# Batched cross-attention with a skip projection and a 4-bit-quantised feed-forward layer

A Trainium2 kernel in raw Bass, and a series of changes to it. Each change is traced through the code, then its result is given.

The kernel pipelines batches over five engine queues, each with a `run_in` prologue (the vector engine's is printed only in part) and a `step(t)` that works on several batches at once. TensorE forms keys, values, scores, attention output and the feed-forward product, in eight PSUM tensors; many of the operands are split into high and low parts. ScalarE centres, exponentiates and makes the high parts; VectorE takes statistics, maxima, reciprocals and most low parts; Pool normalises probabilities, takes inverse deviations and writes the output sums. The sync queue loads inputs, turns the probabilities and the normalised rows, and stores results. Explicit semaphore counts, usually the batch number plus one, order the engines and, together with each queue's own order, protect buffers reused modulo 2, 3 or 4.

## The inputs

The reference program's inputs, by name, type and shape:

~~~text
x: float32 [32, 128, 1024]
ctx_1024: float32 [32, 128, 256]
L0_xattn_Wq: float32 [128, 128]
L0_xattn_Wk: float32 [128, 128]
L0_xattn_Wv: float32 [128, 128]
L0_xattn_Wskip: float32 [128, 128]
L0_ffn_qweight: int32 [512, 1024]
L0_ffn_scales: float32 [1024, 1]
L0_ffn_zeros: float32 [1024, 1]
L0_ffn_bias: float32 [1024]
~~~

## The kernel

This version passes the check below. Parts that the changes do not touch are left out, as marked.

~~~python
import numpy as np
import concourse.bass as bass
from concourse import mybir
from contextlib import ExitStack
F32 = mybir.dt.float32
F32R = mybir.dt.float32r
F16 = mybir.dt.float16
BF16 = mybir.dt.bfloat16
I32 = mybir.dt.int32
ALU = mybir.AluOpType
ACT = mybir.ActivationFunctionType
AX = mybir.AxisListType
def xattn_ffn_program(nc, x, ctx_in, wq, wk, wv, wskip, qweight, scales, zeros, bias, out):
    B, C, N = x.shape
    M = ctx_in.shape[2]
    OUT = qweight.shape[1]
    P = nc.NUM_PARTITIONS
    HALF = 512
    HALVES = N // HALF
    NT = N // P
    MT = M // P
    CHUNKS = 4
    TPC = NT // CHUNKS
    KT = N // P
    QT = qweight.shape[0] // P
    ZT = OUT // P
    EPS = 1e-5
    XN_SCALE = 1024.0
    P_SCALE = 2.0 ** 14
    V_TOP = 2.0 ** 15
    TINY = 1e-10
    SM_SCALE = 1.0 / float(np.sqrt(np.float32(C)))
    ZERO, SCALE, RECIP, QUOT, SPLIT, PRODS, REM, TMP, WORK, TERMS = 0, 1, 2, 3, 4, 8, 12, 13, 14, 16
    PARTS, ROWS = 3, 16
    ROUND = float(2 ** 23)
    es = ExitStack()
    with es:
        def sb(name, shape, dt=F32):
            return es.enter_context(nc.sbuf_tensor("sb_" + name, shape, dt))
        def pb(name, shape, dt=F32):
            return es.enter_context(nc.psum_tensor("ps_" + name, shape, dt))
        def sem(name):
            return es.enter_context(nc.semaphore("s_" + name))
        def sems(name, n):
            return [sem(f"{name}{k}") for k in range(n)]
        wq_sb, wk_sb, wv_sb, wskip_sb = (sb(n, [C, C]) for n in ("wq", "wk", "wv", "wskip"))
        KEY, VAL, SKIP = range(3)
# ... lines 48 to 81 left out
        xnt_hi, xnt_lo = sb("xnt_hi", [P, 2, KT, P], F16), sb("xnt_lo", [P, 2, KT + 1, P], F16)
        prod = sb("prod", [P, HALVES, HALF])
        o_sb = sb("o", [P, 2, OUT])
        st1, st2 = (sb(n, [P, HALVES, 6]) for n in ("st1", "st2"))
        mv1, mv2 = (sb(n, [P, 2]) for n in ("mv1", "mv2"))
        rstd1 = sb("rstd1", [P, 2])
        ve1, ve2, rstd2, nb2, rs2 = (sb(n, [P, 1]) for n in ("ve1", "ve2", "rstd2", "nb2", "rs2"))
        ps_e = [pb(f"e{k}", [P, TPC, M]) for k in range(2)]
        ps_o = [pb(f"o{k}", [P, HALF]) for k in range(HALVES)]
        ps_kv = pb("kv", [P, 2 * M])
        ps_y = [pb(f"y{k}", [P, HALF]) for k in range(HALVES)]
        ps_m = pb("m", [P, HALF])
        x_loaded, ctx_loaded, stored = sems("x_loaded", 4), sems("ctx_loaded", 2), sems("stored", 2)
        wkq_loaded, wvs_loaded = sem("wkq_loaded"), sem("wvs_loaded")
        q_loaded, row_loaded, zs_loaded = sems("q_loaded", QT), sem("row_loaded"), sem("zs_loaded")
        ident_made, ident_zero = sem("ident_made"), sem("ident_zero")
        w_step, w_scaled, proj_done, proj_kept = sem("w_step"), sem("w_scaled"), sem("proj_done"), sem("proj_kept")
        key_done, key_kept, k0_done, xchi0_done, xclo0_done = (sem(n) for n in ("key", "key_kept", "k0", "xchi0", "xclo0"))
        k1_done, recip_done = sem("k1"), sem("recip")
        khi_done, klo_done = sem("khi"), sem("klo")
        nib_done, wf_done, zp_step = sem("nib_done"), sem("wf_done"), sem("zp_step")
        src_done, rows_turned, rows_done, seed_made = sem("src"), sem("rows_turned"), sem("rows"), sem("seed_made")
        st1_done, mv1_done, ve1_done, rstd1_done = (sem(n) for n in ("st1", "mv1", "ve1", "rstd1"))
        xc_done, xchi_done, xclo_done = (sem(n) for n in ("xc", "xchi", "xclo"))
        amax_done, kv_done, t_step, kvhi_done, kvlo_done = (sem(n) for n in ("amax", "kv", "t_step", "kvhi", "kvlo"))
        scores_done, max_done, exp_done = sems("scores", CHUNKS), sems("max", CHUNKS), sems("exp", CHUNKS)
        rsum_done, norm_done = sems("rsum", CHUNKS), sems("norm", CHUNKS)
        phi_done, plo_done, pt_loaded = sems("phi", HALVES), sems("plo", HALVES), sems("pt_loaded", HALVES)
        attn_done, x1_done = sems("attn", HALVES), sems("x1", HALVES)
        st2_done, mv2_done, ve2_done, rstd2_done = (sem(n) for n in ("st2", "mv2", "ve2", "rstd2"))
        nb2_done, xn_done, xnhi_done, xnlo_done = (sem(n) for n in ("nb2", "xn", "xnhi", "xnlo"))
        last_lo_done, last_hi_loaded = sem("last_lo"), sem("last_hi_loaded")
        rs_step, rs_done = sem("rs_step"), sem("rs")
        xnt_loaded = sems("xnt_loaded", 2)
        y_done, prod_done, out_done = sems("y", HALVES), sems("prod", HALVES), sems("out", HALVES)
        def ran(b, back=0):
            return 0 <= b - back < B
        def nth(k, slots, per=16):
            return (k // slots + 1) * per
        def run_steps(step, first):
            for t in range(first, B + 3):
                step(t)
        block = es.enter_context(nc.Block())
        @block.sync
        def _(sp):
            def load_x(k):
                sp.dma_start(x_sb[:, k % 4, :], x[k, :, :]).then_inc(x_loaded[k % 4], 16)
            def load_ctx(k):
                sp.dma_start(ctx_sb[:, k % 2, :], ctx_in[k, :, :]).then_inc(ctx_loaded[k % 2], 16)
# ... lines 131 to 165 left out
            def step(t):
                b, a, c = t, t - 1, t - 3
                if ran(c):
                    for h in range(HALVES):
                        cols = slice(h * HALF, (h + 1) * HALF)
                        sp.wait_ge(out_done[h], c + 1)
                        sp.dma_start(out[c, :, cols], o_sb[:, c % 2, cols]).then_inc(stored[c % 2], 16)
                if ran(t + 3):
                    sp.wait_ge(kv_done, t + 2)
                    load_ctx(t + 3)
                    sp.wait_ge(x1_done[1], a + 1)
                    load_x(t + 3)
                if ran(b):
                    turn_probs(b, 0)
                    turn_probs(b, 1)
                if ran(a):
                    turn_xn(a)
            def run_in():
                sp.wait_ge(kv_done, 1)
                load_ctx(2)
                load_x(3)
                turn_probs(0, 0)
                turn_probs(0, 1)
                sp.wait_ge(kv_done, 2)
                load_ctx(3)
                turn_probs(1, 0)
                sp.wait_ge(kv_done, 3)
                load_ctx(4)
                sp.wait_ge(x1_done[1], 1)
                load_x(4)
                turn_probs(1, 1)
                turn_xn(0)
# ... lines 198 to 202 left out
        def _(pool):
# ... lines 204 to 216 left out
            def write_out(c, h):
                pool.wait_ge(prod_done[h], c + 1)
                if ran(c, 2) and h == 0:
                    pool.wait_ge(stored[c % 2], nth(c - 2, 2, 32))
                cols = slice(h * HALF, (h + 1) * HALF)
                pool.tensor_tensor(o_sb[:, c % 2, cols], prod[:, h, :], x1[:, c % 3, cols],
                                   ALU.add).then_inc(out_done[h], 1)
            def normalise(b, j):
                pool.wait_ge(rsum_done[j], b + 1)
                for t in range(TPC):
                    last = pool.tensor_scalar(prob[:, j, t, :], prob[:, j, t, :], rsum[:, j, t:t + 1], P_SCALE,
                                              ALU.mult, ALU.mult)
                last.then_inc(norm_done[j], 1)
            def inverse_std1(m):
                pool.wait_ge(ve1_done, m + 1)
                if ran(m, 2):
                    pool.wait_ge(kvlo_done, m - 1)
                pool.tensor_tensor(rstd1[:, m % 2:m % 2 + 1], ve1[:, :], neg_half[:, :],
                                   ALU.pow).then_inc(rstd1_done, 1)
            def centred_lo(n, h):
                if h == 0:
                    pool.wait_ge(xchi_done, n)
                cols = slice(h * HALF, (h + 1) * HALF)
                last = pool.tensor_tensor(xc_lo[:, n % 3, cols], xc[:, cols], xc_hi[:, n % 3, cols].bitcast(F32),
                                          ALU.subtract)
                if h == HALVES - 1:
                    last.then_inc(xclo_done, 1)
            def inverse_std2(a):
                pool.wait_ge(ve2_done, a + 1)
                if ran(a, 1):
                    pool.wait_ge(xn_done, a)
                pool.tensor_tensor(rstd2[:, :], ve2[:, :], neg_half[:, :], ALU.pow).then_inc(rstd2_done, 1)
                pool.wait_ge(rstd2_done, a + 1)
                pool.tensor_scalar(nb2[:, :], mv2[:, 0:1], rstd2[:, :], -1.0, ALU.mult,
                                   ALU.mult).then_inc(nb2_done, 1)
            def split_row_sum(a):
                part = xn_lo[:, KT, :].bitcast(BF16)
                pool.wait_ge(xn_done, a + 1)
                if a == 0:
                    pool.wait_ge(seed_made, 4)
                else:
                    pool.wait_ge(xnt_loaded[(a - 1) % 2], nth(a - 1, 2, 32))
                pool.tensor_copy(part[:, 0:3], rs2[:, 0:1].broadcast_to((P, 3))).then_inc(rs_step, 1)
                pool.wait_ge(rs_step, 3 * a + 1)
                pool.tensor_tensor(rs_rest[:, :], rs2[:, :], part[:, 0:1], ALU.subtract).then_inc(rs_step, 1)
                pool.wait_ge(rs_step, 3 * a + 2)
                pool.tensor_copy(part[:, 3:5], rs_rest[:, 0:1].broadcast_to((P, 2))).then_inc(rs_step, 1)
                pool.wait_ge(rs_step, 3 * a + 3)
                pool.tensor_tensor(part[:, 5:6], rs_rest[:, :], part[:, 3:4], ALU.subtract).then_inc(rs_done, 1)
            def xn_low(a):
                pool.wait_ge(xnhi_done, a + 1)
                for k in (0, KT // 2) if a < B - 1 else (0,):
                    last = pool.tensor_tensor(xn_lo[:, k:k + KT // 2, :], xn[:, k:k + KT // 2, :],
                                              xn_hi[:, k:k + KT // 2, :], ALU.subtract)
                last.then_inc(xnlo_done, 1)
            zp_count = [0]
            def link(ins):
                zp_count[0] += 1
                ins.then_inc(zp_step, 1)
                pool.wait_ge(zp_step, zp_count[0])
            def zp(k, n=1):
                return zp_sb[:, k:k + n, :]
            def split(hi, lo, v, tmp):
                link(pool.tensor_scalar(tmp, v, 4097.0, None, ALU.mult))
                link(pool.tensor_tensor(hi, tmp, v, ALU.subtract))
                link(pool.tensor_tensor(hi, tmp, hi, ALU.subtract))
                link(pool.tensor_tensor(lo, v, hi, ALU.subtract))
            def zero_point_quotient():
                pool.wait_ge(zs_loaded, 48)
                split(zp(SPLIT + 2), zp(SPLIT + 3), zp(SCALE), zp(TMP))
                pool.wait_ge(recip_done, 1)
                link(pool.tensor_tensor(zp(QUOT), zp(ZERO), zp(RECIP), ALU.mult))
                split(zp(SPLIT), zp(SPLIT + 1), zp(QUOT), zp(TMP))
# ... lines 290 to 320 left out
            def run_in():
                inverse_std1(0)
                zero_point_quotient()
                inverse_std1(1)
                normalise(0, 0)
                normalise(0, 1)
                centred_lo(1, 0)
                normalise(0, 2)
                centred_lo(1, 1)
                normalise(0, 3)
                zero_point_remainder()
                inverse_std1(2)
                normalise(1, 0)
                centred_lo(2, 0)
                normalise(1, 1)
                centred_lo(2, 1)
                zero_point_rounding()
                inverse_std1(3)
                normalise(1, 2)
                normalise(1, 3)
                inverse_std2(0)
                seed_sources()
                split_row_sum(0)
                xn_low(0)
            def step(t):
                m, n, b, a, q, c = t + 2, t + 1, t, t - 1, t - 2, t - 3
                if 0 <= c < B - 1:
                    write_out(c, 1)
                if ran(b):
                    normalise(b, 0)
                if ran(m):
                    inverse_std1(m)
                if ran(n):
                    centred_lo(n, 0)
                if ran(b):
                    normalise(b, 1)
                    normalise(b, 2)
                if ran(n):
                    centred_lo(n, 1)
                if ran(a):
                    inverse_std2(a)
                if ran(b):
                    normalise(b, 3)
                if ran(q) and a < B - 1:
                    write_out(q, 0)
                if ran(a):
                    split_row_sum(a)
                    xn_low(a)
                if ran(q) and a >= B - 1:
                    write_out(q, 0)
# ... lines 371 to 373 left out
        def _(act):
# ... lines 375 to 377 left out
                act.dma_start(dst, src.rearrange("a (p t) -> (a p) t", t=ZT)).then_inc(zs_loaded, 16)
            def keep_projections():
                act.wait_ge(proj_done, 2)
                for k in (VAL, SKIP):
                    act.activation(proj[:, k, :], ps_m[:, (k - VAL) * C:(k - VAL + 1) * C], ACT.Copy,
                                   scale=(1.0, -1.0)[k - VAL]).then_inc(proj_kept, 1)
            def centre(n):
                act.wait_ge(mv1_done, n + 1)
                if ran(n, 1):
                    act.wait_ge(xclo_done, n)
                act.activation(xc[:, :], x_sb[:, n % 4, :], ACT.Identity, bias=mv1[:, 0:1],
                               scale=-1.0).then_inc(xc_done, 1)
            def centred_hi(n):
                act.wait_ge(xc_done, n + 1)
                if ran(n, 3):
                    act.wait_ge(attn_done[1], n - 2)
                act.activation(xc_hi[:, n % 3, :], xc[:, :], ACT.Copy).then_inc(xchi_done, 1)
            def first_centred_hi(h):
                cols = slice(h * HALF, (h + 1) * HALF)
                act.wait_ge(xc_done, 1)
                act.activation(xc_hi[:, 0, cols], xc[:, cols], ACT.Copy).then_inc(xchi0_done, 1)
            def keys_hi(n):
                if n == 0:
                    act.wait_ge(k0_done, 1)
                    act.wait_ge(rstd1_done, 1)
                    act.activation(k_hi[:, 0, :], ps_o[1][:, 0:M], ACT.Copy,
                                   scale=rstd1[:, 0:1]).then_inc(khi_done, 1)
                    return
                if n == 1:
                    act.wait_ge(k1_done, 1)
                else:
                    act.wait_ge(kv_done, n + 1)
                act.wait_ge(rstd1_done, n + 1)
                if ran(n, 2):
                    act.wait_ge(scores_done[3], n - 1)
                act.activation(k_hi[:, n % 2, :], (ps_y[0] if n == 1 else ps_kv)[:, 0:M], ACT.Copy,
                               scale=rstd1[:, n % 2:n % 2 + 1]).then_inc(khi_done, 1)
            def values_hi(n):
                act.wait_ge(t_step, 4 * (n + 1))
                act.wait_ge(kv_done, n + 1)
                if ran(n, 3):
                    act.wait_ge(attn_done[1], n - 2)
                act.activation(wsk_hi[:, n % 3, :], proj[:, SKIP, :], ACT.Copy, scale=sk_scale[:, :])
                act.activation(v_hi[:, n % 3, :], ps_kv[:, M:2 * M], ACT.Copy,
                               scale=v_scale[:, :]).then_inc(kvhi_done, 1)
            def exps(b, j):
                act.wait_ge(max_done[j], b + 1)
                if ran(b, 1):
                    act.wait_ge(plo_done[j // 2], b)
                for t in range(TPC):
                    done = act.activation(prob[:, j, t, :], ps_e[j % 2][:, t, :], ACT.Exp,
                                          bias=neg_max[:, j, t:t + 1], accum_out=esum[:, j, t:t + 1])
                done.then_inc(exp_done[j], 1)
            def probs_hi(b, h):
                act.wait_ge(norm_done[2 * h], b + 1)
                act.wait_ge(norm_done[2 * h + 1], b + 1)
                if ran(b, 1):
                    act.wait_ge(pt_loaded[h], 32 * b)
                act.activation(p_hi[:, h, :, :].rearrange("n k (t m) -> n k t m", m=P),
                               prob[:, 2 * h:2 * h + 2, :, :].rearrange("n j t (k m) -> n k (j t) m", m=P),
                               ACT.Copy).then_inc(phi_done[h], 1)
            def apply_norm2(a):
                act.wait_ge(nb2_done, a + 1)
                if ran(a, 1):
                    act.wait_ge(xnlo_done, a)
                    act.wait_ge(rs_done, a)
                act.activation(xn[:, :, :].rearrange("c (t e) r -> c t e r", e=2),
                               x1[:, a % 3, :].rearrange("c (t r e) -> c t e r", e=2, r=P),
                               ACT.Identity, bias=nb2[:, :], scale=rstd2[:, :],
                               accum_out=rs2[:, :]).then_inc(xn_done, 1)
            def xn_high(a):
                act.wait_ge(xn_done, a + 1)
                if ran(a, 1):
                    act.wait_ge(xnt_loaded[(a - 1) % 2], nth(a - 1, 2, 32))
                act.activation(xn_hi[:, :, :], xn[:, :, :], ACT.Copy).then_inc(xnhi_done, 1)
            def unpack(k):
                act.wait_ge(nib_done, k + 1)
                act.activation(wf[:, 2 * k, :], nib_sb[:, k % 2, :], ACT.Copy, scale=1.0 / XN_SCALE)
                act.activation(wf[:, 2 * k + 1, :], q_sb[:, k, :], ACT.Copy,
                               scale=1.0 / XN_SCALE).then_inc(wf_done, 1)
            def run_in():
                centre(0)
                first_centred_hi(0)
                keys_hi(0)
                first_centred_hi(1)
                keep_projections()
                centre(1)
                exps(0, 0)
                exps(0, 1)
                centred_hi(1)
                exps(0, 2)
                probs_hi(0, 0)
                exps(0, 3)
                keys_hi(1)
                values_hi(0)
                probs_hi(0, 1)
                centre(2)
                exps(1, 0)
                centred_hi(2)
                exps(1, 1)
                values_hi(1)
                unpack(0)
                exps(1, 2)
                probs_hi(1, 0)
                exps(1, 3)
                unpack(1)
                keys_hi(2)
                values_hi(2)
                probs_hi(1, 1)
                apply_norm2(0)
                xn_high(0)
            def step(t):
                n, b, a = t + 1, t, t - 1
                if ran(n):
                    centre(n)
                if ran(b):
                    exps(b, 0)
                if ran(n):
                    keys_hi(n)
                    values_hi(n)
                    centred_hi(n)
                if ran(b):
                    exps(b, 1)
                if t == 2:
                    unpack(2)
                if ran(b):
                    exps(b, 2)
                    probs_hi(b, 0)
                if t == 2:
                    unpack(3)
                if ran(b):
                    exps(b, 3)
                if ran(a):
                    apply_norm2(a)
                if ran(b):
                    probs_hi(b, 1)
                if ran(a):
                    xn_high(a)
# ... lines 516 to 518 left out
        def _(dve):
            def scale_weights():
# ... lines 521 to 526 left out
                dve.reciprocal(rw[:, :], wmax[:, :]).then_inc(w_step, 1)
                dve.tensor_scalar(w_inv[:, :], wmax[:, :], 1.0 / P_SCALE, None, ALU.mult).then_inc(w_step, 1)
                dve.wait_ge(w_step, 4)
                for w in (wv_sb, wskip_sb):
                    dve.tensor_scalar(w[:, :], w[:, :], rw[:, :], None, ALU.mult).then_inc(w_scaled, 1)
            def stats1(m, h):
                if h == 0:
                    dve.wait_ge(x_loaded[m % 4], nth(m, 4))
                last = dve.bn_stats(st1[:, h, :], x_sb[:, m % 4, h * HALF:(h + 1) * HALF])
                if h == HALVES - 1:
                    last.then_inc(st1_done, 1)
            def aggregate1(m):
                dve.wait_ge(st1_done, m + 1)
                if ran(m, 1):
                    dve.wait_ge(xc_done, m)
                dve.bn_aggr(mv1[:, :], st1[:, :, :]).then_inc(mv1_done, 1)
            def variance1(m):
                dve.wait_ge(mv1_done, m + 1)
                if ran(m, 1):
                    dve.wait_ge(rstd1_done, m)
                dve.tensor_scalar(ve1[:, :], mv1[:, 1:2], EPS, 1.0, ALU.add, ALU.mult).then_inc(ve1_done, 1)
            def context_max(m):
                dve.wait_ge(ctx_loaded[m % 2], nth(m, 2))
                if ran(m, 2):
                    dve.wait_ge(kv_done, m - 1)
                dve.tensor_reduce(amax[:, m % 2:m % 2 + 1], ctx_sb[:, m % 2, :], AX.X, ALU.max,
                                  apply_absolute_value=True).then_inc(amax_done, 1)
            def value_scale(n):
                dve.wait_ge(kv_done, n + 1)
                dve.tensor_scalar(t_scale[:, :], ps_m[:, HALF - 1:HALF], TINY, 1.0 / V_TOP, ALU.max,
                                  ALU.mult).then_inc(t_step, 1)
                dve.wait_ge(t_step, 4 * n + 1)
                dve.reciprocal(v_scale[:, :], t_scale[:, :]).then_inc(t_step, 1)
                dve.tensor_scalar(o_scale[:, n % 3:n % 3 + 1], t_scale[:, :], w_inv[:, :], None,
                                  ALU.mult).then_inc(t_step, 1)
                dve.wait_ge(t_step, 4 * n + 3)
                dve.wait_ge(rstd1_done, n + 1)
                dve.tensor_scalar(sk_scale[:, :], v_scale[:, :], rstd1[:, n % 2:n % 2 + 1], P_SCALE, ALU.mult,
                                  ALU.mult).then_inc(t_step, 1)
            def keep_key():
                dve.wait_ge(key_done, 1)
                dve.tensor_scalar(proj[:, KEY, :], ps_o[0][:, 0:C], -SM_SCALE, None, ALU.mult).then_inc(key_kept, 1)
            def first_centred_lo(h):
                cols = slice(h * HALF, (h + 1) * HALF)
                dve.wait_ge(xchi0_done, h + 1)
                done = dve.tensor_tensor(xc_lo[:, 0, cols], xc[:, cols], xc_hi[:, 0, cols].bitcast(F32), ALU.subtract)
                done.then_inc((xclo0_done, xclo_done)[h], 1)
            def keys_lo(n):
                src = (ps_o[1], ps_y[0], ps_kv)[min(n, 2)]
                if n == 2:
                    dve.wait_ge(kvhi_done, 3)
                dve.wait_ge(khi_done, n + 1)
                dve.scalar_tensor_tensor(k_lo[:, n % 2, :], src[:, 0:M], rstd1[:, n % 2:n % 2 + 1],
                                         k_hi[:, n % 2, :].bitcast(F32), ALU.mult, ALU.subtract).then_inc(klo_done, 1)
            def values_lo(n):
                dve.wait_ge(kvhi_done, n + 1)
                dve.scalar_tensor_tensor(wsk_lo[:, n % 3, :], proj[:, SKIP, :], sk_scale[:, :],
                                         wsk_hi[:, n % 3, :].bitcast(F32), ALU.mult, ALU.subtract)
                dve.scalar_tensor_tensor(v_lo[:, n % 3, :], ps_kv[:, M:2 * M], v_scale[:, :],
                                         v_hi[:, n % 3, :], ALU.mult, ALU.subtract).then_inc(kvlo_done, 1)
            def row_max(b, j):
                dve.wait_ge(scores_done[j], b + 1)
                dve.tensor_reduce(neg_max[:, j, :], ps_e[j % 2][:, :, :], AX.X, ALU.max,
                                  negate=True).then_inc(max_done[j], 1)
            def invert(b, j):
                dve.wait_ge(exp_done[j], b + 1)
                dve.reciprocal(rsum[:, j, :], esum[:, j, :]).then_inc(rsum_done[j], 1)
            def probs_lo(b, h):
                dve.wait_ge(phi_done[h], b + 1)
                dve.tensor_tensor(p_lo[:, h, :, :].rearrange("n k (t m) -> n k t m", m=P),
                                  prob[:, 2 * h:2 * h + 2, :, :].rearrange("n j t (k m) -> n k (j t) m", m=P),
                                  p_hi[:, h, :, :].rearrange("n k (t m) -> n k t m", m=P),
                                  ALU.subtract).then_inc(plo_done[h], 1)
            def residual(a, h):
                cols = slice(h * HALF, (h + 1) * HALF)
                dve.wait_ge(attn_done[h], a + 1)
                if ran(a, 3) and h == 0:
                    dve.wait_ge(out_done[1], a - 2)
                dve.scalar_tensor_tensor(x1[:, a % 3, cols], ps_o[h][:, :], o_scale[:, a % 3:a % 3 + 1],
                                         x_sb[:, a % 4, cols], ALU.mult, ALU.add).then_inc(x1_done[h], 1)
            def stats2(a, h):
                dve.wait_ge(x1_done[h], a + 1)
                last = dve.bn_stats(st2[:, h, :], x1[:, a % 3, h * HALF:(h + 1) * HALF])
                if h == HALVES - 1:
                    last.then_inc(st2_done, 1)
            def aggregate2(a):
                dve.wait_ge(st2_done, a + 1)
                if ran(a, 1):
                    dve.wait_ge(nb2_done, a)
                dve.bn_aggr(mv2[:, :], st2[:, :, :]).then_inc(mv2_done, 1)
                dve.wait_ge(mv2_done, a + 1)
                dve.tensor_scalar(ve2[:, :], mv2[:, 1:2], EPS, XN_SCALE ** -2, ALU.add,
                                  ALU.mult).then_inc(ve2_done, 1)
            def scale_product(q, h):
                dve.wait_ge(y_done[h], q + 1)
                if ran(q, 1):
                    dve.wait_ge(out_done[h], q)
                elif h == 0:
                    dve.wait_ge(row_loaded, 16)
                dve.tensor_tensor(prod[:, h, :], ps_y[h][:, :], scale_row[:, h * HALF:(h + 1) * HALF],
                                  ALU.mult).then_inc(prod_done[h], 1)
            def last_low():
                dve.wait_ge(xnhi_done, B)
                dve.tensor_tensor(xn_lo[:, KT // 2:KT, :], xn[:, KT // 2:, :], xn_hi[:, KT // 2:, :],
                                  ALU.subtract).then_inc(last_lo_done, 1)
            def last_out():
                cols = slice(HALF, 2 * HALF)
                dve.wait_ge(prod_done[1], B)
                dve.wait_ge(stored[(B - 1) % 2], nth(B - 3, 2, 32))
                dve.tensor_tensor(o_sb[:, (B - 1) % 2, cols], prod[:, 1, :], x1[:, (B - 1) % 3, cols],
                                  ALU.add).then_inc(out_done[1], 1)
            def nibbles(k):
                dve.wait_ge(q_loaded[k], 16)
                if k >= 2:
                    dve.wait_ge(wf_done, k - 1)
                dve.tensor_scalar(nib_sb[:, k % 2, :], q_sb[:, k, :], 15, None, ALU.bitwise_and)
                dve.tensor_scalar(q_sb[:, k, :], q_sb[:, k, :], 4, 15, ALU.logical_shift_right,
                                  ALU.bitwise_and).then_inc(nib_done, 1)
            def scale_inverse():
                dve.wait_ge(zs_loaded, 48)
                dve.reciprocal(zp_sb[:, RECIP, :], zp_sb[:, SCALE, :]).then_inc(recip_done, 1)
            def seed_rows():
                dve.wait_ge(rows_turned, 1)
                dve.wait_ge(seed_made, 4)
                dve.tensor_copy(seed_w[0:ROWS, :].rearrange("m (p t) -> m p t", t=ZT),
                                ps_y[0][0:ROWS, :].bitcast(BF16).rearrange("m (t p) -> m p t", p=P)).then_inc(rows_done, 1)
            def run_in():
# ... lines 654 to 660 left out
                first_centred_lo(0)
                keys_lo(0)
                first_centred_lo(1)
                scale_inverse()
                stats1(1, 0)
                stats1(1, 1)
                aggregate1(1)
                row_max(0, 0)
                variance1(1)
                context_max(1)
                row_max(0, 1)
                invert(0, 0)
                value_scale(0)
                invert(0, 1)
                row_max(0, 2)
                row_max(0, 3)
                invert(0, 2)
                stats1(2, 0)
                probs_lo(0, 0)
                invert(0, 3)
                stats1(2, 1)
                keys_lo(1)
                aggregate1(2)
                values_lo(0)
                variance1(2)
                row_max(1, 0)
                probs_lo(0, 1)
                row_max(1, 1)
                invert(1, 0)
                value_scale(1)
                nibbles(0)
                residual(0, 0)
                invert(1, 1)
                context_max(2)
                values_lo(1)
                row_max(1, 2)
                row_max(1, 3)
                stats2(0, 0)
                nibbles(1)
                invert(1, 2)
                stats1(3, 0)
                stats1(3, 1)
                aggregate1(3)
                variance1(3)
                value_scale(2)
                residual(0, 1)
                probs_lo(1, 0)
                invert(1, 3)
                stats2(0, 1)
                aggregate2(0)
                keys_lo(2)
                values_lo(2)
                context_max(3)
                nibbles(2)
                probs_lo(1, 1)
            def step(t):
                m, n, b, a, q, c = t + 2, t + 1, t, t - 1, t - 2, t - 3
                if ran(c):
                    scale_product(c, 1)
                if c == B - 1:
                    last_out()
                if ran(b):
                    row_max(b, 0)
                if ran(n):
                    value_scale(n)
                if t == 2:
                    nibbles(3)
                if ran(m):
                    stats1(m, 0)
                    stats1(m, 1)
                    aggregate1(m)
                if ran(b):
                    invert(b, 0)
                if ran(m):
                    variance1(m)
                if ran(a):
                    residual(a, 0)
                if ran(b):
                    row_max(b, 1)
                    row_max(b, 2)
                if t == 2:
                    seed_rows()
                if ran(a):
                    stats2(a, 0)
                if ran(b):
                    invert(b, 1)
                if ran(n):
                    keys_lo(n)
                    values_lo(n)
                if ran(b):
                    invert(b, 2)
                if ran(a):
                    residual(a, 1)
                if ran(b):
                    row_max(b, 3)
                if ran(a):
                    stats2(a, 1)
                    aggregate2(a)
                if ran(b):
                    invert(b, 3)
                    probs_lo(b, 0)
                if ran(m):
                    context_max(m)
                if ran(q):
                    scale_product(q, 0)
                if a == B - 1:
                    last_low()
                if ran(b):
                    probs_lo(b, 1)
            run_in()
            run_steps(step, 2)
        @block.tensor
        def _(pe):
            HI_LO = ((0, 0), (0, 1), (1, 0))
            wsk_p, xc_p, k_p, v_p = (wsk_hi, wsk_lo), (xc_hi, xc_lo), (k_hi, k_lo), (v_hi, v_lo)
            pt_p, xnt_p = (pt_hi, pt_lo), (xnt_hi, xnt_lo)
            pe.wait_ge(wkq_loaded, 32)
            pe.matmul(ps_o[0][:, 0:C], wk_sb[:, :], wq_sb[:, :], start=True, stop=True).then_inc(key_done, 1)
            pe.wait_ge(key_kept, 1)
            pe.wait_ge(ctx_loaded[0], 16)
            pe.matmul(ps_o[1][:, 0:M], proj[:, KEY, :], ctx_sb[:, 0, :], start=True, stop=True).then_inc(k0_done, 1)
            pe.wait_ge(ident_made, 2)
            pe.wait_ge(w_scaled, 2)
            pe.transpose(ps_m[:, 0:C], wv_sb[:, :], ident[:, :]).then_inc(proj_done, 1)
            pe.transpose(ps_m[:, C:2 * C], wskip_sb[:, :], ident[:, :]).then_inc(proj_done, 1)
            def turn_seed_rows():
                pe.wait_ge(src_done, 4)
                pe.wait_ge(ident_made, 3)
                for t in range(ZT):
                    last = pe.transpose(ps_y[0][0:ROWS, :].bitcast(BF16)[:, t * P:(t + 1) * P], seed_src[:, t, :],
                                        ident16[:, :])
                last.then_inc(rows_turned, 1)
            def scores(b, j):
                if j >= 2:
                    pe.wait_ge(exp_done[j - 2], b + 1)
                elif ran(b, 1):
                    pe.wait_ge(exp_done[j + 2], b)
                for t in range(TPC):
                    cols = slice((j * TPC + t) * P, (j * TPC + t + 1) * P)
                    for i, (s, m) in enumerate(HI_LO):
                        last = pe.matmul(ps_e[j % 2][:, t, :], xc_p[s][:, b % 3, cols], k_p[m][:, b % 2, :],
                                         start=i == 0, stop=i == 2)
                last.then_inc(scores_done[j], 1)
            def keys_values(n):
                pe.wait_ge(ctx_loaded[n % 2], nth(n, 2))
                pe.wait_ge(amax_done, n + 1)
                if ran(n, 1):
                    pe.wait_ge(kvlo_done, n)
                pe.matmul(ps_m[:, HALF - 1:HALF], ones[:, :], amax[:, n % 2:n % 2 + 1], start=True, stop=True)
                if n > 1:
                    pe.matmul(ps_kv[:, 0:M], proj[:, KEY, :], ctx_sb[:, n % 2, :], start=True, stop=True)
                for t in range(MT):
                    last = pe.matmul(ps_kv[:, M + t * P:M + (t + 1) * P], ctx_sb[:, n % 2, t * P:(t + 1) * P],
                                     proj[:, VAL, :], start=True, stop=True)
                last.then_inc(kv_done, 1)
            def second_keys():
                pe.wait_ge(ctx_loaded[1], 16)
                pe.matmul(ps_y[0][:, 0:M], proj[:, KEY, :], ctx_sb[:, 1, :], start=True, stop=True).then_inc(k1_done, 1)
            def skip_attend(a, h):
                cols = slice(h * HALF, (h + 1) * HALF)
                if ran(a, 1):
                    pe.wait_ge(x1_done[h], a)
                for i, (s, m) in enumerate(HI_LO):
                    pe.matmul(ps_o[h][:, :], wsk_p[s][:, a % 3, :], xc_p[m][:, a % 3, cols], start=i == 0, stop=False)
                pe.wait_ge(pt_loaded[h], 32 * (a + 1))
                for k in range(MT):
                    for i, (s, m) in enumerate(HI_LO):
                        last = pe.matmul(ps_o[h][:, :], v_p[s][:, a % 3, k * P:(k + 1) * P], pt_p[m][:, h, k, :],
                                         start=False, stop=k == MT - 1 and i == 2)
                last.then_inc(attn_done[h], 1)
            def ffn_product(q, h, s, kt):
                pe.matmul(ps_y[h][:, :], xnt_p[s][:, q % 2, kt, :], wf[:, kt, h * HALF:(h + 1) * HALF],
                          start=kt == 0 and s == 0, stop=False)
            def ffn_terms(q, h):
                pe.matmul(ps_y[h][:, :], xnt_lo[:, q % 2, KT, :].bitcast(BF16), seed_w[:, h * HALF:(h + 1) * HALF],
                          start=False, stop=True).then_inc(y_done[h], 1)
            def ffn_ready(q, h):
                if ran(q, 1):
                    pe.wait_ge(prod_done[h], q)
                else:
                    pe.wait_ge(rows_done, 1)
# ... lines 842 to 852 left out
            def last_ffn():
                q = B - 1
                for s in range(2):
                    if s == 0:
                        pe.wait_ge(last_hi_loaded, 16)
                    else:
                        pe.wait_ge(xnt_loaded[q % 2], nth(q, 2, 32) - 16)
                    for h in range(HALVES):
                        if s == 0:
                            ffn_ready(q, h)
                        for kt in range(KT):
                            ffn_product(q, h, s, kt)
                        if s == 1:
                            ffn_terms(q, h)
            def keys_ready(b):
                pe.wait_ge(klo_done, b + 1)
                pe.wait_ge(xclo_done, b + 1)
            def run_in():
                pe.wait_ge(klo_done, 1)
                pe.wait_ge(xclo0_done, 1)
                scores(0, 0)
                scores(0, 1)
                pe.wait_ge(proj_kept, 2)
                keys_values(0)
                second_keys()
                pe.wait_ge(xclo_done, 1)
                scores(0, 2)
                scores(0, 3)
                keys_ready(1)
                scores(1, 0)
                scores(1, 1)
                keys_values(1)
                skip_attend(0, 0)
                scores(1, 2)
                scores(1, 3)
                keys_values(2)
                skip_attend(0, 1)
            def step(t):
                n, b, a, q = t + 1, t, t - 1, t - 2
                if ran(b):
                    keys_ready(b)
                    scores(b, 0)
                if ran(n):
                    keys_values(n)
                if ran(a):
                    skip_attend(a, 0)
                if t == 2:
                    turn_seed_rows()
                if ran(b):
                    scores(b, 1)
                    scores(b, 2)
                if ran(a):
                    skip_attend(a, 1)
                if ran(b):
                    scores(b, 3)
                if q == B - 1:
                    last_ffn()
                elif ran(q):
                    ffn(q, 0)
                    ffn(q, 1)
            run_in()
            run_steps(step, 2)
_INS = ["x", "ctx_1024", "L0_xattn_Wq", "L0_xattn_Wk", "L0_xattn_Wv", "L0_xattn_Wskip",
        "L0_ffn_qweight", "L0_ffn_scales", "L0_ffn_zeros", "L0_ffn_bias"]
def kernel(**inputs):
# ... lines 918 to 921 left out
    for name in _INS:
# ... lines 923 to 926 left out
        args.append(nc.dram_tensor(f"in_{name}_dram", a.shape, mybir.dt.from_np(a.dtype), kind="ExternalInput").ap())
    shape = inputs["x"].shape
    out = nc.dram_tensor("out_dram", shape, mybir.dt.float32, kind="ExternalOutput").ap()
# ... lines 930 to 933 left out
~~~

## The check

Each version is built for the chip and then run in the instruction-level simulator with its race detector on. The run must end, and the outputs must be finite and agree with the reference within bounds. A version can fail by a data race (a PSUM bank conflict among them), a semaphore race, a deadlock, NaN or inf, wrong values, a read of memory that it has not written, or a refusal by the build. The simulator fills memory that was never written with NaN and refuses most reads of bytes that still belong to an earlier tile.

## Change 1, to the kernel above

~~~diff
--- before.py
+++ after.py
@@ -237,10 +237,8 @@
                 if h == 0:
                     pool.wait_ge(xchi_done, n)
                 cols = slice(h * HALF, (h + 1) * HALF)
-                last = pool.tensor_tensor(xc_lo[:, n % 3, cols], xc[:, cols], xc_hi[:, n % 3, cols].bitcast(F32),
-                                          ALU.subtract)
-                if h == HALVES - 1:
-                    last.then_inc(xclo_done, 1)
+                pool.tensor_tensor(xc_lo[:, n % 3, cols], xc[:, cols], xc_hi[:, n % 3, cols].bitcast(F32),
+                                   ALU.subtract).then_inc(xclo_done, 1)
             def inverse_std2(a):
                 pool.wait_ge(ve2_done, a + 1)
                 if ran(a, 1):
@@ -384,7 +382,7 @@
             def centre(n):
                 act.wait_ge(mv1_done, n + 1)
                 if ran(n, 1):
-                    act.wait_ge(xclo_done, n)
+                    act.wait_ge(xclo_done, HALVES * n)
                 act.activation(xc[:, :], x_sb[:, n % 4, :], ACT.Identity, bias=mv1[:, 0:1],
                                scale=-1.0).then_inc(xc_done, 1)
             def centred_hi(n):
@@ -464,17 +462,17 @@
                 centre(1)
                 exps(0, 0)
                 exps(0, 1)
+                keys_hi(1)
                 centred_hi(1)
                 exps(0, 2)
                 probs_hi(0, 0)
                 exps(0, 3)
-                keys_hi(1)
                 values_hi(0)
+                exps(1, 0)
                 probs_hi(0, 1)
                 centre(2)
-                exps(1, 0)
+                exps(1, 1)
                 centred_hi(2)
-                exps(1, 1)
                 values_hi(1)
                 unpack(0)
                 exps(1, 2)
@@ -569,8 +567,8 @@
             def first_centred_lo(h):
                 cols = slice(h * HALF, (h + 1) * HALF)
                 dve.wait_ge(xchi0_done, h + 1)
-                done = dve.tensor_tensor(xc_lo[:, 0, cols], xc[:, cols], xc_hi[:, 0, cols].bitcast(F32), ALU.subtract)
-                done.then_inc((xclo0_done, xclo_done)[h], 1)
+                dve.tensor_tensor(xc_lo[:, 0, cols], xc[:, cols], xc_hi[:, 0, cols].bitcast(F32),
+                                  ALU.subtract).then_inc(xclo_done, 1)
             def keys_lo(n):
                 src = (ps_o[1], ps_y[0], ps_kv)[min(n, 2)]
                 if n == 2:
@@ -672,20 +670,20 @@
                 invert(0, 0)
                 value_scale(0)
                 invert(0, 1)
+                keys_lo(1)
                 row_max(0, 2)
                 row_max(0, 3)
                 invert(0, 2)
                 stats1(2, 0)
                 probs_lo(0, 0)
                 invert(0, 3)
+                row_max(1, 0)
                 stats1(2, 1)
-                keys_lo(1)
                 aggregate1(2)
                 values_lo(0)
                 variance1(2)
-                row_max(1, 0)
+                row_max(1, 1)
                 probs_lo(0, 1)
-                row_max(1, 1)
                 invert(1, 0)
                 value_scale(1)
                 nibbles(0)
@@ -791,6 +789,10 @@
                                         ident16[:, :])
                 last.then_inc(rows_turned, 1)
             def scores(b, j):
+                if j == 0:
+                    pe.wait_ge(klo_done, b + 1)
+                if j % (CHUNKS // HALVES) == 0:
+                    pe.wait_ge(xclo_done, HALVES * b + 1 + j // (CHUNKS // HALVES))
                 if j >= 2:
                     pe.wait_ge(exp_done[j - 2], b + 1)
                 elif ran(b, 1):
@@ -864,21 +866,14 @@
                             ffn_product(q, h, s, kt)
                         if s == 1:
                             ffn_terms(q, h)
-            def keys_ready(b):
-                pe.wait_ge(klo_done, b + 1)
-                pe.wait_ge(xclo_done, b + 1)
             def run_in():
-                pe.wait_ge(klo_done, 1)
-                pe.wait_ge(xclo0_done, 1)
                 scores(0, 0)
                 scores(0, 1)
                 pe.wait_ge(proj_kept, 2)
                 keys_values(0)
                 second_keys()
-                pe.wait_ge(xclo_done, 1)
                 scores(0, 2)
                 scores(0, 3)
-                keys_ready(1)
                 scores(1, 0)
                 scores(1, 1)
                 keys_values(1)
@@ -890,7 +885,6 @@
             def step(t):
                 n, b, a, q = t + 1, t, t - 1, t - 2
                 if ran(b):
-                    keys_ready(b)
                     scores(b, 0)
                 if ran(n):
                     keys_values(n)
~~~

The change makes `xclo_done` count halves, moves the waits of `keys_ready` into `scores`, and reorders the `run_in` sequences of the activation and vector engines. Two things are to be checked: whether each count of `xclo_done` awaited in `scores` and `centre` implies that the halves concerned are finished, and whether the reordered `keys_hi(1)`, `exps`, `keys_lo(1)` and `row_max` calls form no cycle of waits.

Each half of `xc_lo` adds one to `xclo_done`: two from `first_centred_lo`, then two per batch from `centred_lo`. `centre(1)` awaits 2 and `centred_hi(1)` follows it, so Pool's increments come after the vector engine's pair. Half h of batch b thus brings the count to `2b + 1 + h`. `scores(b, 0)` awaits `2b + 1` and `scores(b, 2)` awaits `2b + 2`; chunks 0–1 and 2–3 are the two 512-column halves. `centre(n)` awaits `2n`, both halves of batch `n - 1`.

`keys_hi(1)` needs `second_keys`, issued before `scores(0, 2)`, and the deviation that follows `variance1(1)`. `keys_lo(1)` needs `keys_hi(1)`, which stands behind `exps(0, 0)` and `exps(0, 1)`; their `row_max` calls precede `keys_lo(1)`. `exps(1, 0)` needs `row_max(1, 0)`, held by nothing later than `exps(0, 3)`; its `scores(1, 0)` awaits `exps(0, 2)`, `keys_lo(1)` and `centred_hi(1)`. `exps(1, 1)` needs `row_max(1, 1)`, behind `values_lo(0)`, whose `values_hi(0)` comes first. Each wait leads to earlier activation work, so no circle closes.

Verdict: it passes the check.

Result: the version passed the check.

## Change 2, on top of change 1

This one passes the check and is taken as given; a later change starts from it.

~~~diff
--- before.py
+++ after.py
@@ -96,7 +96,7 @@
         q_loaded, row_loaded, zs_loaded = sems("q_loaded", QT), sem("row_loaded"), sem("zs_loaded")
         ident_made, ident_zero = sem("ident_made"), sem("ident_zero")
         w_step, w_scaled, proj_done, proj_kept = sem("w_step"), sem("w_scaled"), sem("proj_done"), sem("proj_kept")
-        key_done, key_kept, k0_done, xchi0_done, xclo0_done = (sem(n) for n in ("key", "key_kept", "k0", "xchi0", "xclo0"))
+        key_done, key_kept, k0_done, xchi0_done = (sem(n) for n in ("key", "key_kept", "k0", "xchi0"))
         k1_done, recip_done = sem("k1"), sem("recip")
         khi_done, klo_done = sem("khi"), sem("klo")
         nib_done, wf_done, zp_step = sem("nib_done"), sem("wf_done"), sem("zp_step")
~~~

## Change 3, on top of change 2

~~~diff
--- before.py
+++ after.py
@@ -467,12 +467,13 @@
                 exps(0, 2)
                 probs_hi(0, 0)
                 exps(0, 3)
+                keys_hi(1)
                 values_hi(0)
-                exps(1, 0)
                 probs_hi(0, 1)
                 centre(2)
+                exps(1, 0)
+                centred_hi(2)
                 exps(1, 1)
-                centred_hi(2)
                 values_hi(1)
                 unpack(0)
                 exps(1, 2)
~~~

The change adds a `keys_hi(1)` call after `exps(0, 3)` in the activation engine's `run_in`, and moves `exps(1, 0)` behind `centre(2)` and `exps(1, 1)` behind `centred_hi(2)`. Two things are to be checked: whether every write of `k_hi[:, 1, :]` is ordered against its readers `keys_lo(1)` and `scores(1, 0)`, and whether `khi_done` at `n + 1` implies that `keys_hi(n)` has finished for every `keys_lo(n)`.

The version it starts from already calls `keys_hi(1)` ahead of `centred_hi(1)`, so `run_in` now writes `k_hi[:, 1, :]` twice, the second time behind `exps(0, 3)`. That `exps` needs `row_max(0, 3)`, queued after `keys_lo(1)`, so this reader precedes the second write. `scores(1, 0)` awaits `klo_done` at 2, `xclo_done` at 3 and `exp_done[2]` at 1. These lead back to the first `keys_hi(1)`, `centred_hi(1)` and `exps(0, 2)`, all ahead of the second write, and the `n == 1` path has no wait on `scores_done`. Nothing orders the matmul's read of `k_hi[:, 1, :]` against the second write: a data race.

`khi_done` reaches 3 before `keys_hi(2)` makes it 4, so `n + 1` no longer names `keys_hi(n)`. `keys_lo(2)` is still held by `kvhi_done` at 3, and later calls follow `invert(b, 1)`, whose `exps(b, 1)` comes after `keys_hi(n)`.

The second write recomputes from the same `ps_y[0]` and `rstd1` values, so a chip would store the same bytes; the ordering rule is what breaks.

Verdict: it fails with a data race.

Result: the version failed with a data race.

~~~text
RaceCondition: Single-core race (core 0)
READ(sb_k_hi) without proper synchronization with prior op WRITE(sb_k_hi) which is Activation instruction #24, but this READ is only synchronized with Activation instructions through #20.
Prior Instruction I-2219 : ACT Activation wait:S[s_rstd1]>=2 out=[dt.float32r@sb_k_hi_set+256:[[512, 128], [1, 256]]] in=[dt.float32@ps_y0_set:[[512, 128], [1, 256]], 0, dt.float32@sb_rstd1_set+1:[[2, 128], [1, 1]], 0] func=ActivationFunctionType.Copy  update:S[s_khi]++1
Current Instruction I-5821 :  PE Matmult wait:S[s_exp2]>=1 out=[dt.float32@ps_e0_set:[[512, 128], [1, 256]]] in=[dt.float32r@sb_k_hi_set+256:[[512, 128], [1, 256]], dt.float32r@sb_xc_hi_set+1024:[[3072, 128], [1, 128]]] start_tensor_calc=True stop_tensor_calc=False tile_size=(128, 128) tile_position=(0, 0) 
~~~

## Change 4, to the kernel above

~~~diff
--- before.py
+++ after.py
@@ -384,7 +384,7 @@
             def centre(n):
                 act.wait_ge(mv1_done, n + 1)
                 if ran(n, 1):
-                    act.wait_ge(xclo_done, n)
+                    act.wait_ge(xclo_done, HALVES * n)
                 act.activation(xc[:, :], x_sb[:, n % 4, :], ACT.Identity, bias=mv1[:, 0:1],
                                scale=-1.0).then_inc(xc_done, 1)
             def centred_hi(n):
@@ -464,6 +464,7 @@
                 centre(1)
                 exps(0, 0)
                 exps(0, 1)
+                keys_hi(1)
                 centred_hi(1)
                 exps(0, 2)
                 probs_hi(0, 0)
~~~

The change raises the count of `xclo_done` that `centre` awaits from `n` to `HALVES * n`, and adds a `keys_hi(1)` call before `centred_hi(1)` in `run_in`. Two things are to be checked: whether `xclo_done` can reach `HALVES * n` before `centre(n)` has run, and whether the `keys_hi` calls keep `khi_done` and `k_hi[:, 1, :]` in step with `keys_lo` and `scores`.

In this kernel `xclo_done` counts batches. `first_centred_lo(0)` adds to `xclo0_done`, `first_centred_lo(1)` adds one to `xclo_done`, and `centred_lo` adds one per batch under `if h == HALVES - 1:`. `HALVES` is 2, so `centre(1)` awaits 2 while batch 0 supplies 1. The next increment belongs to `centred_lo(1, 1)`, which Pool issues behind `centred_lo(1, 0)`, and that awaits `xchi_done` at 1. `centred_hi(1)` raises it, but stands behind `centre(1)` on the activation queue, which is strict FIFO by the Trainium skill's "PSUM — Partial Sum Buffer". So `centre(1)` waits for Pool, Pool for `centred_hi(1)`, and `centred_hi(1)` for `centre(1)`. `exps(0, 0)` is stuck behind it too, which stops `invert(0, 0)` and `scores(0, 2)` on `exp_done[0]`.

The added `keys_hi(1)` leaves the one after `exps(0, 3)` in place. `khi_done` reaches 2 at the first, so `keys_lo(1)` and `scores(1, 0)` would read `k_hi[:, 1, :]` unordered against the second write. That is a second fault, but both calls are queued behind `centre(1)`, so the deadlock is met first.

Verdict: it deadlocks.

Result: the version deadlocked.

~~~text
DeadlockException: Deadlock detected!
simulate(): machine quiescent with 54 timeline(s) still parked — deadlock:
  core 0 I-2196: parked on SemWait { wait: SyncWait { sync_type: semaphore, id: 144, ant_name: Some("s_xclo"), wait_mode: sem_ge_imm, wait_value: Some(2), wait_reg: None }, receive_overhead_ns: 8 }
  core 0 I-2198: parked on DeviceAcquire { device: Engine { engine: Activation, component: WAIT_STAGE }, role: OTHER, parts: DeviceParts { mask: 65535, mode: 0 } }
  core 0 I-2199: parked on DeviceAcquire { device: Engine { engine: Activation, component: WAIT_STAGE }, role: OTHER, parts: DeviceParts { mask: 65535, mode: 0 } }
  core 0 I-2201: parked on DeviceAcquire { device: Engine { engine: Activation, component: WAIT_STAGE }, role: OTHER, parts: DeviceParts { mask: 65535, mode: 0 } }
[cut]
~~~
